# A change to a kernel

A Trainium2 kernel in raw Bass. Each change is traced through the code before it is run; then its result is given, and at the end why.

## The inputs

From the reference program:

~~~python
kernel_name = 'mk_gnn_resnorm_d2_gnn_r8_ce1a88'
~~~

The reference program's inputs, by name, type and shape:

~~~text
x: float32 [6250, 256]
src: int32 [206250]
dst: int32 [206250]
edge_attr_128: float32 [206250, 128]
edge_attr_64: float32 [206250, 64]
L0_gnn_W_message: float32 [320, 256]
L0_gnn_mlp_W0: float32 [256, 256]
L0_gnn_mlp_b0: float32 [256]
L0_gnn_mlp_W1: float32 [256, 256]
L0_gnn_mlp_b1: float32 [256]
L0_gnn_mlp_W2: float32 [256, 256]
L0_gnn_mlp_b2: float32 [256]
L0_gnn_ln_aggr_scale: float32 [256]
L0_gnn_ln_aggr_bias: float32 [256]
L0_gnn_ln_out_scale: float32 [256]
L0_gnn_ln_out_bias: float32 [256]
L1_gnn_w_W: float32 [256, 256]
L1_gnn_w_b: float32 [256]
L1_gnn_ew_W: float32 [128, 256]
L1_gnn_ew_b: float32 [256]
L1_gnn_a_W: float32 [768, 1]
L1_gnn_a_b: float32 [1]
~~~

## The kernel

This version passes the check below. Parts that the changes do not touch are left out, as marked.

~~~python
from contextlib import ExitStack
import concourse.bass as bass
from concourse import mybir
ALU = mybir.AluOpType
ACT = mybir.ActivationFunctionType
F32 = mybir.dt.float32
BF16 = mybir.dt.bfloat16
I32 = mybir.dt.int32
U32 = mybir.dt.uint32
U16 = mybir.dt.uint16
AX = mybir.AxisListType
P = 128
GROUPS = (7, 7, 7, 7, 6)
TURN = len(GROUPS)
CH = sum(GROUPS)
TOFF = tuple(sum(GROUPS[:u]) for u in range(TURN))
L = 16
U = 2
TILES = L * U
EB = 4
SUMS = (5, 5, 5, 4, 4, 4, 4, 4)
HR = 4
SA = sum(SUMS)
NB_SUMS = len(SUMS)
# ... lines 25 to 30 left out
def sizes(n_nodes, n_edges):
# ... lines 32 to 35 left out
    chunks = -(-used // SA)
    block_chunks = (used + blocks) // CH + blocks
    return dict(used=used, tiles=tiles, blocks=blocks, gp=-(-used // P), passes=passes, most_passes=max(chunks * blocks, passes) + 2,
                chunks=chunks, block_chunks=block_chunks, rec_tiles=block_chunks * CH + blocks, sum_tiles=used + SA)
def build(nc, a, n_nodes, n_edges):
# ... lines 41 to 60 left out
    assert RT + CH <= RC * P
# ... lines 62 to 74 left out
    with ExitStack() as top:
        def sb(name, shape, dt=F32, ctx=top):
            return ctx.enter_context(nc.sbuf_tensor(name, shape, dt))
        def sem(name, ctx=top):
            return ctx.enter_context(nc.semaphore(name))
# ... lines 80 to 89 left out
        opened = sem("opened")
        def wait_alone(eng, *waits):
            waits = [(on, eng.to_reg(count)) for on, count in waits]
            eng.wait_ge(opened, 1)
            for on, count in waits:
                eng.wait_ge(on, count)
# ... lines 96 to 151 left out
        with ExitStack() as ctx:
# ... lines 153 to 220 left out
            idx_in = stage_sem("idx_in")
# ... lines 222 to 249 left out
            def _(sp):
                sp.dma_start(dst_g[:], a["dst_groups"]).then_inc(idx_in, 16)
                sp.dma_start(dst_i[:], a["dst"]).then_inc(idx_in, 16)
                sp.dma_start(hi_i[:], a["src"]).then_inc(idx_in, 16)
                sp.dma_start(src_i[:], a["src"][:, 0:NTA]).then_inc(idx_in, 16)
# ... lines 255 to 257 left out
                for n, name in enumerate(("a_tgt", "a_nbr")):
# ... lines 259 to 279 left out
                for at, line in enumerate((block_i[:, 1:], tile_i, edges_i)):
# ... lines 281 to 301 left out
            def _(pe):
                for j, (g0, many) in enumerate(PIECES):
# ... lines 304 to 327 left out
            def _(act):
# ... lines 329 to 333 left out
                for j, (g0, many) in enumerate(PIECES):
# ... lines 335 to 343 left out
            def _(dve):
# ... lines 345 to 387 left out
                dve.wait_ge(idx_in, 4 * 16)
# ... lines 389 to 443 left out
                link(v.tensor_scalar(cnt[:, 0:NB], cnt[:, 0:NB], 1.0 / SA, (SA - 1) / (2.0 * SA), ALU.mult, ALU.add))
# ... lines 445 to 451 left out
                link(v.scalar_tensor_tensor(begin[:, 0:NB], first[:, 0:NB], -float(SA), lo[:], ALU.mult, ALU.add))
# ... lines 453 to 460 left out
                link(v.scalar_tensor_tensor(tile_p[:], pass_n[:], float(SA), tile_p[:], ALU.mult, ALU.add))
# ... lines 462 to 498 left out
                link(v.tensor_scalar(cnt[:, 0:NB], cnt[:, 0:NB], 1.0 / CH, (CH - 1) / (2.0 * CH), ALU.mult, ALU.add))
# ... lines 500 to 506 left out
                link(v.scalar_tensor_tensor(first[:, 0:NB], first[:, 0:NB], float(CH), iota_h[:, 0:NB], ALU.mult, ALU.add))
# ... lines 508 to 527 left out
                link(v.tensor_copy(q_start[:], most[:]))
                link(v.tensor_scalar(over[:], q_cum[:, NS - 1:NS], float(NS), None, ALU.is_gt))
                link(v.tensor_scalar(left[:], cnt_p[:], over[:, 0:1], None, ALU.mult))
                link(v.tensor_scalar(redo[:], over[:], float(NS - 1), 1.0, ALU.mult, ALU.add))
                dve.wait_ge(sums_ready, 1)
                link(v.tensor_copy(block_c[:], banks[2][:, 0:NCK + 1]))
                link(v.tensor_scalar(c_turns[:, 0:1], cum[:, NB - 1:NB], 2.0, None, ALU.max))
                link(v.tensor_scalar(c_turns[:, 1:2], cum[:, NB - 1:NB], 2.0, -1.0, ALU.max, ALU.add))
                link(v.tensor_copy(c_block[:], block_c[:]))
                link(v.scalar_tensor_tensor(c_tile[:], gnum_c[:, 0:NCK + 1], float(CH), block_c[:], ALU.mult, ALU.add))
                link(v.memset(c_go[:, 0:1], 0.0))
                link(v.tensor_tensor(c_go[:, 1:NCK + 1], block_c[:, 1:NCK + 1], block_c[:, 0:NCK], ALU.is_equal))
                link(v.tensor_scalar(c_low[:], c_go[:], 1.0, -LOWEST, ALU.subtract, ALU.mult))
                link(v.tensor_scalar(block_c[:], block_c[:], float(P), float(LAST_ROWS), ALU.mult, ALU.add))
                link(v.tensor_scalar(c_tail[:], block_c[:], float(n_nodes - (P - LAST_ROWS)), None, ALU.min))
        with ExitStack() as ctx:
            rows = sb("rows", [P, SA, W0], F32, ctx)
            hot = [sb(f"hot{u}", [P, max(SUMS), P], F32, ctx) for u in range(HR)]
            picked = [sb(f"picked{j}", [P, max(SUMS)], I32, ctx) for j in range(NB_SUMS)]
            rel = sb("rel", [P, SA], F32, ctx)
            base_cur = sb("base_cur", [P, 1], F32, ctx)
            go = sb("go", [P, 1], F32, ctx)
            feats = sb("feats", [P, 2 * EB * P], F32, ctx)
            unused = sb("unused", [P, EB, D + 2], BF16, ctx)
            r_cur = sb("r_cur", [P, TILES], F32, ctx)
            fold = sb("fold", [P, U, L // 2, NBP], BF16, ctx)
            starts = sb("starts", [P, U, NBP], BF16, ctx)
            not_after = sb("not_after", [P, L, L], BF16, ctx)
            parts = sb("parts", [P, TILES, NBP + L], BF16, ctx)
            HALF = (NBP + L) // 2
            half = sb("half", [P, TILES, HALF], BF16, ctx)
            assert HALF % 2 == 1
            few = sb("few", [P, TILES, HALF // 2 + 1], BF16, ctx)
            hb = sb("hb", [P, TILES, NBP], BF16, ctx)
            rank = sb("rank", [P, TILES], BF16, ctx)
            rank_two = sb("rank_two", [P, TILES, 2], BF16, ctx)
            key_two = sb("key_two", [P, 3, TILES, 2], BF16, ctx)
            r_two = sb("r_two", [P, 3, TILES, 2], BF16, ctx)
            slot = sb("slot", [P, TILES, P], BF16, ctx)
            tagged = sb("tagged", [P, TILES, 3, 2, NBP], BF16, ctx)
            sorted_bf = sb("sorted_bf", [P, 3, N2], BF16, ctx)
            r_rest = sb("r_rest", [P, TILES], F32, ctx)
            out_rows = [sb(f"out_rows{u}", [P, P], F32, ctx) for u in range(U)]
            at_now = [sb(f"at_now{u}", [P, 1], I32, ctx) for u in range(U)]
            x_blk = sb("x_blk", [P, D], F32, ctx)
            s_cur = sb("s_cur", [P, W0], F32, ctx)
            s_t = sb("s_t", [P, (KC + 1) * P], F32, ctx)
            u_n = sb("u_n", [P, D], F32, ctx)
            u2 = sb("u2", [P, D], F32, ctx)
            stats = sb("stats", [P, 6], F32, ctx)
            mv = sb("mv", [P, 2], F32, ctx)
            rstd = sb("rstd", [P, 1], F32, ctx)
            std = sb("std", [P, 1], F32, ctx)
            eps = [sb(f"eps{n}", [P, 1], F32, ctx) for n in range(3)]
            h_t = sb("h_t", [P, KC, P], F32, ctx)
            lifted = s_t[:, 0:KC * P].rearrange("p (c n) -> p c n", c=KC)
            x1_cur = u_n
            x1_t = h_t
            tab = sb("tab", [P, HW], F32, ctx)
            p_cur = sb("p_cur", [P, 1], F32, ctx)
            dve_done = sem("dve_done2", ctx)
            f_in = [sem(f"f_in{k}", ctx) for k in range(2)]
            x_in = [sem(f"x_in{j}", ctx) for j in range(NB_SUMS)]
            e_in = [sem(f"e_in{j}", ctx) for j in range(NB_SUMS)]
            o = {n: sem(n, ctx) for n in (
                "y_ready", "logit_ready", "hb_ready", "tri_ready", "tri_kept", "paired", "looked", "halved", "ranked",
                "slot_ready", "tagged_ready", "sorted", "rows_ready", "at_ready", "summed", "hot_ready",
                "picked_ready", "tot_ready", "base_ready", "rel_ready", "go_ready", "keys_ready", "folded", "packed", "turned", "parts_ready", "seeded", "primed")}
            rows_out = sem("rows_out", ctx)
            nx = {n: sem("n_" + n, ctx) for n in (
                "x", "s", "sps", "st", "agg", "h0", "h0ps", "h0t", "y0", "y1", "y2", "lift0", "lift1",
                "res0", "res1", "res2", "back", "x1", "x1ps", "x1t", "hid", "tab", "tab_out", "x1_out", "dve", "p", "var", "std", "root")}
            block = ctx.enter_context(nc.Block())
            TR, ND, YT = banks[7][:, 0:(KC + 1) * P], banks[7][:, 0:D], banks[7][:, D:2 * D]
            TRI = banks[4][:, 0:N2]
            LOGITS = (banks[0], banks[1], banks[2], banks[3], banks[6])
            RING = [b for many in (5, 4, 5, 4, 5, 4, 5) for b in range(many)]
            assert len(RING) == TILES
            SINCE = [next(n for n in range(1, TILES + 1) if RING[(kk - n) % TILES] == RING[kk]) for kk in range(TILES)]
            def logits_of(kk):
# ... lines 608 to 617 stand in the diff
            def block_at(eng, p):
                return eng.value_load(block_i[:, bass.ds(p, 1)], min_val=0, max_val=NB)
            def tile_at(eng, p):
                return eng.value_load(tile_i[:, bass.ds(p, 1)], min_val=0, max_val=USED)
            def edges_at(eng, p):
                return eng.value_load(edges_i[:, bass.ds(p, 1)], min_val=0, max_val=EP + 1)
            @block.sync
            def _(sp):
                def load_x(p):
                    sp.wait_ge(nx["x1"], p)
                    d = block_at(sp, p)
                    sp.dma_start(x_blk[:], a["x"][bass.ds(d * P, P), :]).then_inc(nx["x"], 16)
                n = count_of(sp)
                with passes_of(sp, 0, n) as p:
                    e = edges_at(sp, p)
                    t0 = tile_at(sp, p)
                    for c in range(TILES // EB):
                        sp.wait_ge(o["y_ready"], p * TILES + (c * EB - EB + Y0))
                        sp.dma_start(feats[:, c % 2 * EB * P:(c % 2 + 1) * EB * P],
                                     a["edge128"][:, bass.ds(e * (TILES * P) + c * EB * P, EB * P)]).then_inc(f_in[c % 2], 16)
                        j, at = c, STARTS[c]
                        sp.wait_ge(o["summed"], p * NB_SUMS + (j + 1))
                        sp.dma_start(rows[:, at:at + SUMS[j], D:W0], a["edge64"][:, bass.ds(t0 + at, SUMS[j]), :]).then_inc(e_in[j], 16)
                        if c == 0:
                            load_x(p)
                load_x(n)
                wait_alone(sp, (nx["tab_out"], n * 16 + 16))
            @block.gpsimd
            def _(pool):
                p_ = nc.gpsimd
                def write(p, u):
                    wait_alone(pool, (o["rows_ready"], p * U + (u + 1)), (o["at_ready"], p * U + (u + 1)), (rows_out, p * (U * 16) + u * 16))
                    pool.indirect_dma_start(out=recs, out_offset=bass.IndirectOffsetOnAxis(ap=at_now[u][0:N2, :].bitcast(U32), axis=0),
                                            in_=out_rows[u][0:N2, :], in_offset=None).then_inc(rows_out, 16)
                def gathers(p, *batches):
# ... lines 653 to 658 stand in the diff
                            ).then_inc(x_in[j], 16)
                for u in range(U):
                    p_.memset(out_rows[u][:], 0.0).then_inc(o["rows_ready"], 1)
                n = count_of(pool)
                with passes_of(pool, 0, n) as p:
                    gathers(p, 0)
                    write(p, 0)
                    gathers(p, 1, 2)
                    write(p, 1)
                    gathers(p, 3, 4, 5, 6, 7)
                for m in range(2):
                    for u in range(U):
                        write(n + m, u)
                pool.wait_ge(rows_out, n * (U * 16) + 2 * U * 16)
            @block.tensor
            def _(pe):
                mm = nc.tensor.matmul
                def edge(p, kk):
                    c = kk // EB
                    if kk % EB == 0:
                        pe.wait_ge(f_in[c % 2], p * (TILES // EB // 2 * 16) + (c // 2 + 1) * 16)
                    if kk % 2 == 0:
                        pe.wait_ge(o["seeded"], p * TILES + (kk + 2))
                    y = logits_of(kk)
                    f0 = kk % (2 * EB)
                    mm(y, feats[:, f0 * P:(f0 + 1) * P], w_edge[:], start=False, stop=True, skip_group_check=True
                       ).then_inc(o["y_ready"], 1)
                def add_rows(p, kk):
                    for s in range(SA):
                        if SUM_AT[s] != kk:
                            continue
                        j = BATCH[s]
                        if s == 0:
                            pe.wait_ge(nx["s"], p + 1)
                        if s == STARTS[j]:
                            size = SUMS[j] * 16
                            pe.wait_ge(x_in[j], p * size + size)
                            pe.wait_ge(e_in[j], p * 16 + 16)
                            pe.wait_ge(o["hot_ready"], p * NB_SUMS + (j + 1))
                        ins = mm(S_PS, hot[j % HR][:, s - STARTS[j], :], rows[:, s, :], start=(s == 0), stop=(s == SA - 1),
                                 skip_group_check=True)
                        if s == STARTS[j] + SUMS[j] - 1:
                            ins.then_inc(o["summed"], 1)
                def triangle(p):
                    pe.wait_ge(o["tot_ready"], p + 1)
                    pe.wait_ge(o["packed"], p * U + 1)
                    for n in range(2):
                        ins = mm(TRI, below_bf[:], fold[:, :, n, :], start=(n == 0), stop=(n == 1))
                    ins.then_inc(o["tri_ready"], 1)
                def sort(w, u, tiles, last=False):
                    if tiles[0] == 0:
                        if u == 0:
                            pe.wait_ge(o["slot_ready"], w * 4 + 4)
                            pe.wait_ge(o["tagged_ready"], w + 1)
                        pe.wait_ge(o["rows_ready"], w * U + (u + U))
                        if u == 1 and not last:
                            pe.wait_ge(o["tri_kept"], w + 1)
                    for t in tiles:
                        at = u * L + t
                        ins = mm(SORT, slot[:, at, :], tagged[:, at, :, :, :].rearrange("p n f b -> p (n f b)"), start=(t == 0),
                                 stop=(t == L - 1), skip_group_check=True)
                    if tiles[-1] == L - 1:
                        ins.then_inc(o["sorted"], 1)
                def turn_rows(w, u):
                    pe.wait_ge(o["packed"], w * U + (u + 1))
                    for n in range(3):
                        ins = mm(TURNED, sorted_bf[:, n, :], ident_bf[:], start=(n == 0), stop=(n == 2), skip_group_check=True)
                    ins.then_inc(o["turned"], 1)
                def turn_s(d):
                    pe.wait_ge(nx["s"], d + 1)
                    for c in range(KC):
                        nc.tensor.transpose(TR[:, c * P:(c + 1) * P], s_cur[:, c * P:(c + 1) * P], ident[:])
                    nc.tensor.transpose(TR[0:DE0, KC * P:(KC + 1) * P], s_cur[:, D:W0], ident[:]).then_inc(nx["sps"], 1)
                def messages(d):
                    pe.wait_ge(nx["st"], d + 1)
                    for c in range(KC):
                        mm(ND[:, 0:D], s_t[:, c * P:(c + 1) * P], w_msg[:, c, :], start=(c == 0), stop=False)
                    mm(ND[:, 0:D], s_t[0:DE0, KC * P:(KC + 1) * P], w_msg[0:DE0, KC, :], start=False,
                       stop=True).then_inc(nx["agg"], 1)
                def turn(out, src, done):
# ... lines 739 to 741 left out
                def layer(n, before):
                    def fn(d):
                        pe.wait_ge(nx[before], d + 1)
# ... lines 745 to 766 left out
                def body(p):
                    for kk in range(TILES):
                        edge(p, kk)
                        add_rows(p, kk)
                        for u, first in enumerate((4, 12)):
# ... lines 772 to 798 left out
            def _(act):
                s = nc.scalar
                AHEAD = 3
                def seed(p, kk):
                    act.wait_ge(o["logit_ready"], p * TILES + (kk - SINCE[kk % TILES] + 1 + LOG0))
# ... lines 804 to 815 left out
                def pick(p, j, tile):
                    if not isinstance(p, int):
                        act.wait_ge(o["summed"], p * NB_SUMS + (j + 1))
                    s.copy(picked[j][:, 0:SUMS[j]], src_i[:, bass.ds(tile + STARTS[j], SUMS[j])]).then_inc(o["picked_ready"], 1)
                SUM_KK = [SUM_AT[at] for at in STARTS]
                pick_at = {(SUM_KK[j + 1] + 2 if j + 1 < NB_SUMS else TILES - 1): j for j in range(NB_SUMS)}
# ... lines 822 to 885 left out
                for j in range(NB_SUMS):
# ... lines 887 to 914 left out
            def _(dve):
# ... lines 916 to 976 left out
                def split_logits(w, at):
                    wait_alone(dve, (o["logit_ready"], w * TILES + LOG0))
# ... lines 979 to 990 left out
                def edge(p, kk):
                    dve.wait_ge(o["y_ready"], p * TILES + (kk + 1 + Y0))
                    v.scalar_tensor_tensor(unused[:, kk % EB, :], logits_of(kk), 0.0, a_relu[:], ALU.max, ALU.mult,
# ... lines 994 to 996 left out
                def local(p, tile):
                    wait_alone(dve, (o["base_ready"], p + 1))
                    v.tensor_scalar(rel[:], dst_f[:, bass.ds(tile, SA)], base_cur[:, 0:1], None, ALU.subtract
# ... lines 1000 to 1003 left out
                def one_hot(p, j):
                    if not isinstance(p, int):
                        dve.wait_ge(o["summed"], p * NB_SUMS + (j - HR + 1 + SUM0))
                    shape = [P, SUMS[j], P]
                    at = STARTS[j]
                    v.tensor_tensor(hot[j % HR][:, 0:SUMS[j], :], iota[:].unsqueeze(1).to_broadcast(shape),
                                    rel[:, at:at + SUMS[j]].unsqueeze(2).to_broadcast(shape), ALU.is_equal).then_inc(o["hot_ready"], 1)
                def take_sums(p):
                    dve.wait_ge(o["summed"], p * NB_SUMS + (NB_SUMS + SUM0))
# ... lines 1013 to 1077 left out
                SUM_KK = [SUM_AT[s] for s in STARTS]
                hot_at = {SUM_KK[j - 2] + 1: j for j in range(2, NB_SUMS)}
# ... lines 1080 to 1126 left out
                dve.sem_inc(o["y_ready"], Y0)
                dve.sem_inc(o["logit_ready"], LOG0)
                dve.sem_inc(o["summed"], SUM0)
# ... lines 1130 to 1135 left out
                for n, e in enumerate((LN_EPS, LN_EPS, RES_EPS)):
# ... lines 1137 to 1217 left out
                    step(v.tensor_tensor(mine[:], upto[:, :, 1:L + 1].rearrange("p b t -> p t b"), hb[:], ALU.mult))
                    step(v.tensor_reduce(rank[:], mine[:], AX.X, ALU.add))
                    cells = [P, L, NB]
                    step(v.tensor_reduce(key_now[:], key[:, :, tiles].rearrange("p n t -> p t n"), AX.X, ALU.add))
                    step(v.tensor_tensor(tagged[:, :, 0, 0:NB], hb[:], key_now[:].unsqueeze(2).to_broadcast(cells), ALU.mult))
                    step(v.tensor_tensor(tagged[:, :, 1, 0:NB], hb[:], r_all[:, bass.ds(g * L + TILES, L)].unsqueeze(2).to_broadcast(cells),
                                         ALU.mult))
                    assert count[0] == NG_STEPS
                def q_now(g):
                    return dve.value_load(q_start[0:1, bass.ds(g, 1)], min_val=0, max_val=NS * (L + 1))
                def again(q):
                    wait_alone(dve, (sorted_ready, q + 1))
                    v.tensor_tensor(slot[:], iota_one[:].unsqueeze(1).to_broadcast([P, L, P]),
                                    rank[:].unsqueeze(2).to_broadcast([P, L, P]), ALU.is_equal).then_inc(slot_ready, 1)
                    wait_alone(dve, (slot_ready, q * 2 + 1))
                    v.tensor_scalar(rank[:], rank[:], -float(P), None, ALU.add).then_inc(slot_ready, 1)
                    wait_alone(dve, (slot_ready, q * 2 + 2))
                dve.sem_inc(sorted_ready, 1)
                dve.sem_inc(rows_ready, 1)
                redone(dve, group, again)
            @block.tensor
            def _(pe):
                mm = nc.tensor.matmul
                def group(g):
                    pe.wait_ge(found, g + 1)
                    for t in range(L):
                        ins = mm(TRI, below_bf[:], hb[:, t, :], start=(t == 0), stop=(t == L - 1))
                    ins.then_inc(tri_ready, 1)
                def again(q):
                    pe.wait_ge(slot_ready, q * 2 + 1)
                    pe.wait_ge(rows_ready, q + 1)
                    for t in range(L):
                        ins = mm(SORT, tagged[:, t, :, :].rearrange("p f b -> p (f b)"), slot[:, t, :], start=(t == 0),
                                 stop=(t == L - 1))
                    ins.then_inc(sorted_ready, 1)
                redone(pe, group, again)
            @block.scalar
            def _(act):
                s = nc.scalar
                def again(q):
                    act.wait_ge(sorted_ready, q + 2)
                    act.wait_ge(sent, q + 1)
                    s.copy(out_rows[0:N2, :], SORT).then_inc(rows_ready, 1)
                redone(act, lambda g: None, again)
            @block.gpsimd
            def _(pool):
                p = nc.gpsimd
                def group(g):
                    lo = pool.value_load(q_start[0:1, bass.ds(g, 1)], min_val=0, max_val=NS * (L + 1))
                    p.tensor_copy(rel[:], at_rel[:, bass.ds(g, 1)]).then_inc(place_step, 1)
                    p.tensor_copy(rem[:], left[:, bass.ds(g, 1)]).then_inc(place_step, 1)
                    wait_alone(pool, (place_step, g * 2 + lo * 6 + 2))
                def again(q, g):
                    def step(n, ins):
                        ins.then_inc(place_step, 1)
                        wait_alone(pool, (place_step, g * 2 + q * 6 + (2 + n)))
                    step(1, p.tensor_scalar(any_left[:], rem[:], 0.0, None, ALU.is_gt))
                    step(2, p.tensor_tensor(at_f[:], rel[:], any_left[:], ALU.mult))
                    step(3, p.tensor_tensor(at_f[:], at_f[:], dump[:], ALU.add))
                    step(4, p.tensor_scalar(rem[:], rem[:], -float(P), None, ALU.add))
                    step(5, p.tensor_scalar(rel[:], rel[:], float(P), None, ALU.add))
                    step(6, p.tensor_copy(at_now[:], at_f[:]))
                    wait_alone(pool, (rows_ready, q + 2))
                    pool.indirect_dma_start(out=recs, out_offset=bass.IndirectOffsetOnAxis(ap=at_now[0:N2, :].bitcast(U32), axis=0),
                                            in_=out_rows[0:N2, :], in_offset=None).then_inc(again_out, 16)
                    wait_alone(pool, (again_out, q * 16 + 16))
                    pool.sem_inc(sent, 1)
                pool.sem_inc(sent, 1)
                n = pool.value_load(redo[0:1, 0:1], min_val=1, max_val=NS)
                with pool.Fori(0, n) as g:
                    lo = pool.value_load(q_start[0:1, bass.ds(g, 1)], min_val=0, max_val=NS * (L + 1))
                    hi = pool.value_load(q_end[0:1, bass.ds(g, 1)], min_val=1, max_val=NS * (L + 1))
                    group(g)
                    with pool.Fori(lo, hi) as q:
                        again(q, g)
        mid.close()
        with ExitStack() as ctx:
            code_i = sb("code_i", [P, RC * P], I32, ctx)
            lane_f = sb("lane_f", [P, RC * P], F32, ctx)
            nbr_all = sb("nbr_all", [P, RC * P], I32, ctx)
# ... lines 1298 to 1303 stand in the diff
            iota_bf = sb("iota_bf", [P, P], BF16, ctx)
            w = sb("w", [P, CH, P], F32, ctx)
            m_diag = [sb(f"m_diag{u}", [P, P], F32, ctx) for u in range(2)]
            m_old = sb("m_old", [P, 1], F32, ctx)
            p_here = sb("p_here", [P, 1], F32, ctx)
            best = [sb(f"best{u}", [P, 1], F32, ctx) for u in range(TURN)]
            m_new = [sb(f"m_new{u}", [P, 1], F32, ctx) for u in range(TURN)]
            m_rest = [sb(f"m_rest{u}", [P, 1], F32, ctx) for u in range(TURN)]
            decay = [sb(f"decay{u}", [P, 1], F32, ctx) for u in range(TURN)]
            o_cur = sb("o_cur", [P, HW], F32, ctx)
            inv = sb("inv", [P, 1], F32, ctx)
            y_cur = sb("y_cur", [P, D], F32, ctx)
            x1_cur = sb("x1_cur", [P, D], F32, ctx)
            stats = sb("stats_f", [P, 6], F32, ctx)
            mv = sb("mv_f", [P, 2], F32, ctx)
            std = sb("std_f", [P, 1], F32, ctx)
            rstd = sb("rstd_f", [P, 1], F32, ctx)
            eps = sb("eps_f", [P, 1], F32, ctx)
            out_cur = sb("out_cur", [P, D], F32, ctx)
            T_PS, M_PS, O_PS = pairs[0:2], banks[4:6], banks[6:8]
            PIECE = min(4, RC)
            recs_in = [[sem(f"recs_in{n}{k}", ctx) for k in range(2)] for n in range(2)]
            split = sem("split", ctx)
            decoded = sem("decoded", ctx)
            flipped = sem("flipped", ctx)
            CHUNKS = [(0, 0, PIECE), (1, 0, PIECE)] + [(n, c, min(4, RC - c)) for n in range(2) for c in range(PIECE, RC, 4)]
            idx_in = [sem(f"idx_in{u}", ctx) for u in range(TURN)]
            nbr_in = [sem(f"nbr_in{u}", ctx) for u in range(TURN)]
            def sems(name):
                return [sem(f"{name}{u}", ctx) for u in range(TURN)]
            summed = sems("weighted")
            logit_ready = sems("lg_ready")
            x_ready = sems("x_ready")
            turned = sems("turned")
            max_steps = sems("max_steps")
            m_row = sems("m_row")
            decay_ready = sems("decay_ready")
            below_ready = sems("below_ready")
# ... lines 1342 to 1347 stand in the diff
            var_ready = sem("var_ready", ctx)
            std_ready = sem("std_ready", ctx)
            res_ready = sem("res_ready", ctx)
            tail_out = sem("tail_out", ctx)
            rows_done = sem("rows_done", ctx)
            block = ctx.enter_context(nc.Block())
            BEST, NEW, REST, DIAG = (4, 1), (4, 2), (4, 3), (4, 4)
            def back(i, u, n):
                return (i, u - n) if u >= n else (i - 1, u - n + TURN)
            def wait_group(eng, sems, i, u, n=0, step=(1, 1)):
                i, u = back(i, u, n)
                eng.wait_ge(sems[u], i * step[0] + step[1])
            def count_of(eng):
                return eng.value_load(c_turns[0:1, 0:1], min_val=2, max_val=NCK)
            def turns(eng, step):
                n = count_of(eng)
                last = eng.value_load(c_turns[0:1, 1:2], min_val=1, max_val=NCK)
                for u in range(TURN):
                    step(0, u, first=min(u, 2), ends=0)
                with passes_of(eng, 1, n) as i:
                    for u in range(TURN):
                        step(i, u, first=2, ends=0)
                for u in range(2):
                    step(last, TURN + u, first=2, ends=u + 1)
                return last
            def block_of(eng, i):
                return eng.value_load(c_block[0:1, bass.ds(i, 1)], min_val=0, max_val=NB)
            def tile_of(eng, i):
                return eng.value_load(c_tile[0:1, bass.ds(i, 1)], min_val=0, max_val=RT)
            def group(u):
                return slice(TOFF[u], TOFF[u] + GROUPS[u])
            @block.sync
            def _(sp):
                for k, (c0, c1) in enumerate(((0, PIECE), (PIECE, RC))):
                    for n in range(2):
                        whole = recs[n * SPAN:(n + 1) * SPAN, :].rearrange("(c p w) o -> p c (w o)", p=P, w=P)
                        sp.dma_start(staged[:, n, c0:c1, :], whole[:, c0:c1, :]).then_inc(recs_in[n][k], 16)
                sp.wait_ge(decoded, 1)
                n = count_of(sp)
                last = sp.value_load(c_turns[0:1, 1:2], min_val=1, max_val=NCK)
                def load_idx(i):
                    t = tile_of(sp, i)
                    for u in range(TURN):
                        wait_alone(sp, (nbr_in[u], i * (GROUPS[u] * 16)))
                        sp.dma_start(nbr_idx[u][:], nbr_all[:, bass.ds(t + TOFF[u], GROUPS[u])]).then_inc(idx_in[u], 16)
                def load_x1(i):
                    d = block_of(sp, i)
                    if not isinstance(i, int):
                        wait_alone(sp, (x1_used, i))
                    sp.dma_start(x1_cur[:], x1_rows[bass.ds(d * P, P), :]).then_inc(x1_in, 16)
                def store(i):
                    d = sp.value_load(c_block[0:1, bass.ds(i, 1)], min_val=0, max_val=NB - 1)
                    tail = sp.value_load(c_tail[0:1, bass.ds(i, 1)], min_val=0, max_val=n_nodes - (P - LAST_ROWS))
                    wait_alone(sp, (res_ready, i + 1), (rows_done, i * 16))
                    if LAST_ROWS < P:
                        sp.dma_start(a["out"][bass.ds(tail, P - LAST_ROWS), :], out_cur[LAST_ROWS:P, :]).then_inc(tail_out, 16)
                        wait_alone(sp, (tail_out, i * 16 + 16))
                    sp.dma_start(a["out"][bass.ds(d * P, LAST_ROWS), :], out_cur[0:LAST_ROWS, :]).then_inc(rows_done, 16)
                load_idx(1)
                load_x1(0)
                with passes_of(sp, 1, n) as i:
                    load_idx(i + 1)
                    load_x1(i)
                    store(i - 1)
                store(last)
                wait_alone(sp, (rows_done, n * 16))
                for u in range(TURN):
                    wait_alone(sp, (idx_in[u], n * 16 + 16))
            @block.gpsimd
            def _(pool):
# ... lines 1418 to 1429 stand in the diff
                def row(i, u):
                    wait_group(pe, max_steps, i, u, step=DIAG)
                    mm(M_PS[u % 2][:, 0:P], ones[:], m_diag[u % 2][:], start=True, stop=True).then_inc(m_row[u], 1)
                def turn(i, u, first):
                    wait_group(pe, x_ready, i, u)
                    if first >= 2:
                        wait_group(pe, max_steps, i, u, 2 if u else 1, BEST)
                    for k in range(GROUPS[u]):
                        ins = nc.tensor.transpose(T_PS[u % 2][:, k * P:(k + 1) * P], w[:, TOFF[u] + k, :], ident[:])
                    ins.then_inc(turned[u], 1)
                def weigh(i, u, first):
                    wait_group(pe, w_ready, i, u)
                    if first >= 2:
                        wait_group(pe, added, i, u, 2 if u else 1)
                    for k in range(GROUPS[u]):
                        ins = mm(O_PS[u % 2][:, 0:HW], w[:, TOFF[u] + k, :], nbr[:, TOFF[u] + k, :], start=(k == 0),
                                 stop=(k == GROUPS[u] - 1))
                    ins.then_inc(summed[u], 1)
                def step(i, u, first, ends):
                    if first >= 1 and ends < 2:
                        row(*back(i, u, 1))
                    if not ends:
                        turn(i, u, 2 if not isinstance(i, int) else u)
                    if first >= 1 and ends < 2:
                        bi, bu = back(i, u, 1)
                        weigh(bi, bu, 2 if not isinstance(i, int) else bu)
                for j, (n, c, many) in enumerate(CHUNKS):
                    pe.wait_ge(recs_in[n][0 if c == 0 else 1], 16)
                    if j >= 8:
                        pe.wait_ge(split, j - 7)
                    for k in range(many):
                        ins = nc.tensor.transpose(banks[j % 8][:, k * P:(k + 1) * P], staged[:, n, c + k, :], ident[:])
                    ins.then_inc(flipped, 1)
                pe.wait_ge(split, len(CHUNKS))
                turns(pe, step)
            @block.scalar
            def _(act):
                s = nc.scalar
                def place_logits(i, u):
                    wait_group(act, logit_ready, i, u)
                    act.wait_ge(summed[u], i)
                    for k in range(GROUPS[u]):
                        ins = s.activation(w[:, TOFF[u] + k, :], off[:, TOFF[u] + k, :], ACT.Identity,
                                           bias=logit[u][:, k:k + 1])
                    ins.then_inc(x_ready[u], 1)
                def decays(i, u):
                    wait_group(act, max_steps, i, u, step=NEW)
                    former = m_new[u - 1] if u else m_old
                    s.activation(decay[u][:], m_new[u][:], ACT.Exp, scale=-1.0, bias=former[:, 0:1]).then_inc(decay_ready[u], 1)
                def weights(i, u):
                    wait_group(act, below_ready, i, u)
                    s.activation(w[:, group(u), :], w[:, group(u), :], ACT.Exp).then_inc(w_ready[u], 1)
                def deviation(i):
                    act.wait_ge(var_ready, i + 1)
                    s.activation(std[:], mv[:, 1:2], ACT.Sqrt, bias=eps[:, 0:1]).then_inc(std_ready, 1)
                def step(i, u, first, ends):
                    if not ends:
                        place_logits(i, u)
                    if first >= 1 and ends < 2:
                        decays(*back(i, u, 1))
                        weights(*back(i, u, 1))
                    if u == 3 and not isinstance(i, int):
                        deviation(i - 1)
                last = turns(act, step)
                deviation(last)
            @block.vector
            def _(dve):
                v = nc.vector
                v.memset(m_new[TURN - 1][:], LOWEST)
                v.memset(o_cur[:], 0.0)
                v.memset(eps[:], RES_EPS)
                v.tensor_copy(iota_bf[:], iota_one[:])
                for j, (n, c, many) in enumerate(CHUNKS):
                    dve.wait_ge(flipped, j + 1)
                    v.tensor_copy((code_i, r_at)[n][:, c * P:(c + many) * P], banks[j % 8][:, 0:many * P]).then_inc(split, 1)
                    if j == 0:
                        dve.wait_ge(split, 1)
                        for u in range(TURN):
                            v.tensor_scalar(nbr_idx[u][:], code_i[:, group(u)], DST - 1, None, ALU.bitwise_and).then_inc(idx_in[u], 16)
                dve.wait_ge(split, len(CHUNKS))
# ... lines 1510 to 1515 left out
                def begin(i):
# ... lines 1517 to 1521 left out
                    v.scalar_tensor_tensor(m_old[:], m_new[TURN - 1][:], go, low, ALU.mult, ALU.add).then_inc(begun, 1)
                    v.tensor_copy(p_here[:], p_all[:, bass.ds(d, 1)]).then_inc(begun, 1)
                    wait_alone(dve, (begun, i * 2 + 2))
                def mask(i, u, t):
                    dve.wait_ge(x_ready[u], i)
                    for k in range(GROUPS[u]):
                        v.tensor_scalar(off[:, TOFF[u] + k, :], iota_bf[:], lane_f[:, bass.ds(t + (TOFF[u] + k), 1)], MASKED,
                                        ALU.not_equal, ALU.mult)
                def logits(i, u, t):
                    dve.wait_ge(nbr_in[u], (i + 1) * (GROUPS[u] * 16))
                    v.tensor_tensor(logit[u][:], r_at[:, bass.ds(t + TOFF[u], GROUPS[u])],
# ... lines 1533 to 1549 left out
                def add(i, u, first):
                    wait_group(dve, summed, i, u)
# ... lines 1552 to 1560 left out
                def scale(i):
                    wait_group(dve, added, i, TURN - 1)
# ... lines 1563 to 1615 left out
    ins = dict(
        x=np.pad(f["x"], ((0, none + P - n_nodes), (0, 0))),
        src=lanes(f["src"]),
        dst=lanes(f["dst"]),
        dst_groups=tiles.reshape(P, z["gp"], P),
        edge64=np.ascontiguousarray(e64.reshape(z["sum_tiles"], P, -1).transpose(1, 0, 2)),
# ... lines 1622 to 1634 left out
        ins[n] = f[f"L0_gnn_ln_{n}"].reshape(1, -1)
# ... lines 1636 to 1649 left out
~~~

## The check

Each version is built for the chip and then run in the instruction-level simulator with its race detector on. The run must end, and the outputs must be finite and agree with the reference within bounds. A version can fail by a data race, a semaphore race, a deadlock, NaN or inf, wrong values, a read of memory that it has not written, or a refusal by the build. The simulator fills memory that was never written with NaN and refuses most reads of bytes that still belong to an earlier tile.

## Change 1, to the kernel above

~~~diff
--- before.py
+++ after.py
@@ -608,10 +608,11 @@
                 return LOGITS[RING[kk % TILES]][:, 0:D + 2]
             SORT, TURNED, S_PS = banks[4][:, 0:3 * N2], banks[4][0:N2, 3 * N2:3 * N2 + P], banks[5][:, 0:W0]
             assert 3 * N2 + P <= 512
-            Y0, LOG0, SUM0 = 2 * EB, max(n - kk for kk, n in enumerate(SINCE)), NB_SUMS
+            Y0, LOG0, SUM0 = TILES, max(n - kk for kk, n in enumerate(SINCE)), NB_SUMS
             STARTS = [sum(SUMS[:j]) for j in range(NB_SUMS)]
             BATCH = [j for j, n in enumerate(SUMS) for _ in range(n)]
             FIRST, LAST = 3, 30
+            GATHER_AT = [11 + s * (TILES - 1) // SA for s in range(SA)]
             SUM_AT = [FIRST + s * (LAST - FIRST + 1) // SA for s in range(SA)]
             def count_of(eng):
                 return eng.value_load(passes[0:1, 0:1], min_val=EP, max_val=NPM - 1)
@@ -653,6 +654,7 @@
                     for j in batches:
                         wait_alone(pool, (o["picked_ready"], p * NB_SUMS + (j + 1)), (o["summed"], p * NB_SUMS + (j + 1)))
                         for s in range(SUMS[j]):
+                            wait_alone(pool, (o["y_ready"], p * TILES + GATHER_AT[STARTS[j] + s]))
                             pool.indirect_dma_start(
                                 out=rows[:, STARTS[j] + s, 0:D], out_offset=None, in_=a["x"],
                                 in_offset=bass.IndirectOffsetOnAxis(ap=picked[j][:, s:s + 1].bitcast(U32), axis=0),
@@ -1298,6 +1300,7 @@
             r_at = sb("r_at", [P, RC * P], F32, ctx)
             staged = sb("staged", [P, 2, RC, P], F32, ctx)
             nbr = sb("nbr", [P, CH, HW], F32, ctx)
+            apart = sb("apart_f", [P, CH, 2], F32, ctx)
             nbr_idx = [sb(f"nbr_idx{u}", [P, GROUPS[u]], I32, ctx) for u in range(TURN)]
             logit = [sb(f"logit{u}", [P, GROUPS[u]], F32, ctx) for u in range(TURN)]
             off = sb("off", [P, CH, P], BF16, ctx)
@@ -1342,6 +1345,7 @@
             w_ready = sems("w_ready")
             added = sems("added")
             begun = sem("begun", ctx)
+            set_apart = sem("set_apart", ctx)
             bent = sem("bent_f", ctx)
             x1_in = sem("x1_in", ctx)
             x1_used = sem("x1_used", ctx)
@@ -1418,12 +1422,15 @@
                 n = count_of(pool)
                 with passes_of(pool, 0, n) as i:
                     for u in range(TURN):
+                        wait_alone(pool, (idx_in[u], i * 16 + 16), (summed[u], i), (set_apart, i * TURN + u))
                         for k in range(GROUPS[u]):
-                            wait_alone(pool, (idx_in[u], i * 16 + 16), (summed[u], i))
                             pool.indirect_dma_start(
                                 out=nbr[:, TOFF[u] + k, :], out_offset=None, in_=nodetab,
                                 in_offset=bass.IndirectOffsetOnAxis(ap=nbr_idx[u][:, k:k + 1].bitcast(U32), axis=0),
                             ).then_inc(nbr_in[u], 16)
+                            nc.gpsimd.memset(apart[:, TOFF[u] + k, 0:1], 0.0)
+                            ins = nc.gpsimd.memset(apart[:, TOFF[u] + k, 1:2], 0.0)
+                        ins.then_inc(set_apart, 1)
             @block.tensor
             def _(pe):
                 mm = nc.tensor.matmul
~~~

### Trace

1. The diff in order.
   - `Y0` goes from 8 to `TILES` (32), so the `y_ready` offset moves. `GATHER_AT` is new, with 34 entries.
   - `gathers` gains one `y_ready` wait per row gather on Pool.
   - `apart` [128, 31, 2] F32 is new in the last stage.
   - Semaphore `set_apart` is new.
   - In Pool's last loop the waits move from per `k` to per group, and `set_apart` is added. Two memsets follow each gather, and the group's last memset increments.

2. `Y0`. DVE runs `dve.sem_inc(o["y_ready"], Y0)`, and PE adds one per `edge`. After edge kk of pass p the value is 32 + 32p + kk + 1. DVE waits `p * TILES + (kk + 1 + Y0)`, the same number. Sync waits `p * TILES + (c * EB - EB + Y0)`: c=0 gives 28, c=1 gives 32, c=2 gives 36 (edge 3 done, chunk 0 of `feats` free), c=7 gives 56 (edge 23, chunk 5 free). In pass 1, c=0 needs 60, meaning edge 27, so chunk 6 is free. The reuse distance is unchanged.

3. Can PE increments and the initial 32 meet a wait in either order? PE's first edge waits `f_in[0]`. That DMA waits for `y_ready` of 28, which only the `sem_inc` can supply because PE has issued no edge. Hence 32 always precedes PE's first increment. Pool's pass-0 waits of 11 to 32 are met by the `sem_inc` alone, and 33 to 41 by PE's in-order completions.

4. `GATHER_AT[s] = 11 + s*31//34`: s=0 gives 11, s=4 gives 14, s=14 gives 23, s=18 gives 27, s=33 gives 11+30 = 41. Does PE wait for a gather that waits for a later edge? At `add_rows(p, kk)` PE has issued edge kk, so the count will be 32+32p+kk+1. Batch 0 starts at kk=3: 36 against 14. Batch 3 starts at s=15, kk = 3+420//34 = 15: 48 against 27. Batch 7 starts at s=30, kk = 27: 60 against 41. Each is already covered. In the last pass the largest need is 32(n-1)+41, below the final 32n+32.

5. Does the delayed Pool stream block `write`? `write(p, 0)` follows s=4, edge count 14 of pass p-1. `write(p, 1)` follows s=14, edge count 23 of pass p-1. With two initial `rows_ready` increments, `write(p, u)` needs the copy of window p-1. The next copy into `out_rows[u]` belongs to window p. The lines placing that copy are left out, but `sort` is driven from `body(p)` and the trailing writes run to n+1. This fits window p in pass p, after both writes are reachable. Batch 7 of pass p ends by edge count 9 of pass p, before the next pass's first threshold of 11. No cycle appears.

6. Are picked indices or `rows` overwritten early? The `picked_ready` and `summed` waits remain ahead of the gathers. An extra wait only delays them, and PE still requires all `SUMS[j] * 16` in `x_in[j]`.

7. Registers: `wait_alone` makes one count register per call, now 34 more sites in the loop. The last stage already made 31 calls with two such counts each in a loop body, using the same helper. Register use there exceeds the addition.

8. Last stage. The condition `idx_in[u] >= 16i+16, summed[u] >= i` does not depend on k, so testing it once ahead of all k guards the same `nbr_idx[u]` reads and `nbr` writes. `load_idx` still waits for the full `nbr_in[u]` before replacing indices.

9. `set_apart`: waits are 0, 1, 2, 3, 4 in turn 0, then 5 at i=1, u=0. Each completed group adds one, so each wait needs only earlier groups; at i=n-1, u=4 it needs 5n-1. It is incremented by Pool alone.

10. Memsets: only the last per group increments. Are earlier ones ordered against next turn's writes of the same bytes? The Trainium skill's GPSIMD reference gives each Q7 core its own 16 partitions and has it finish its share before starting the next instruction, while semaphore completion joins all cores. These memsets touch the same partitions on the same core, so the last completion covers them. `apart` is never read, and the SBUF target with F32 zero is legal for Pool. Indices reach 25+5 = 30 and column 1, inside bounds. Growth is 248 bytes per partition; the total cannot be formed. This stage has about 76 printed local semaphores, and one more gives no overflow in view.

11. The riskiest access is the late row gather of batch 7. `x_in[j]` guards its data, and 41 against 60 closes its progress. The memsets touch private bytes. The forecast is that the version passes, with residual risk in omitted copy placement and space.

Verdict before the run: it passes the check (chance of passing: 90 in 100).

### Result

The version passed the check. It also gave the right result on a Trainium2 chip.

## Why change 1 passed

A near version failed with a semaphore race:

~~~text
SemaphoreRace: Pool (I-1106) waits for semaphore $104 x_in0 >= 16, which can be met by Pool (I-1095) (incremented it to 16) and also by Pool (I-1098) (incremented it to 32): on hardware the wait may pass after either.
~~~

From that version to this one (the hunks that bear on the fault; 3 others are left out):

~~~diff
--- before.py
+++ after.py
@@ -609,9 +609,9 @@
             SORT, TURNED, S_PS = banks[4][:, 0:3 * N2], banks[4][0:N2, 3 * N2:3 * N2 + P], banks[5][:, 0:W0]
             assert 3 * N2 + P <= 512
-            Y0, LOG0, SUM0 = 2 * EB, max(n - kk for kk, n in enumerate(SINCE)), NB_SUMS
+            Y0, LOG0, SUM0 = TILES, max(n - kk for kk, n in enumerate(SINCE)), NB_SUMS
             STARTS = [sum(SUMS[:j]) for j in range(NB_SUMS)]
             BATCH = [j for j, n in enumerate(SUMS) for _ in range(n)]
             FIRST, LAST = 3, 30
-            IN_FLIGHT = 2
+            GATHER_AT = [11 + s * (TILES - 1) // SA for s in range(SA)]
             SUM_AT = [FIRST + s * (LAST - FIRST + 1) // SA for s in range(SA)]
             def count_of(eng):
@@ -651,14 +651,9 @@
                     pool.indirect_dma_start(out=recs, out_offset=bass.IndirectOffsetOnAxis(ap=at_now[u][0:N2, :].bitcast(U32), axis=0),
                                             in_=out_rows[u][0:N2, :], in_offset=None).then_inc(rows_out, 16)
-                def landed(p, s):
-                    j = BATCH[s]
-                    wait_alone(pool, (x_in[j], p * (SUMS[j] * 16) + (s - STARTS[j] + 1) * 16))
                 def gathers(p, *batches):
                     for j in batches:
                         wait_alone(pool, (o["picked_ready"], p * NB_SUMS + (j + 1)), (o["summed"], p * NB_SUMS + (j + 1)))
                         for s in range(SUMS[j]):
-                            before = STARTS[j] + s - IN_FLIGHT
-                            if before >= 0:
-                                landed(p, before)
+                            wait_alone(pool, (o["y_ready"], p * TILES + GATHER_AT[STARTS[j] + s]))
                             pool.indirect_dma_start(
                                 out=rows[:, STARTS[j] + s, 0:D], out_offset=None, in_=a["x"],
~~~

The easiest place to break was the pacing of Pool's row gathers. Each now waits on `o["y_ready"]`, and the batch semaphore `x_in[j]` is read only by PE, for `p * size + size` with `size = SUMS[j] * 16`. That value needs every gather of the batch, so no single completion can stand in for another.

The near version paced with `landed`. Before the third gather, with `IN_FLIGHT = 2`, Pool waited `x_in0 >= 16` while the first two gathers of batch 0 could both be in flight on that semaphore. The message names these: I-1106 waits, and I-1095 (to 16) or I-1098 (to 32) can meet it. The deciding rule is in the message. The Trainium skill's DMA page agrees: two DMAs in flight sharing a semaphore can fill an intermediate count early.

The replacement must also make progress. PE's matmul increments complete in program order, and `Y0 = TILES` puts the count at 32 + 32p + kk + 1 after edge kk. Batch 7 is needed at kk = 27 (count 60 in pass 0) and its last gather asks for 41. With the old `Y0` of 8 PE would not get that far: at kk = 3, where it needs batch 0, the count would be 12, short of the 14 that the batch's last gather asks for, so PE and Pool would block each other (not run).

The trace in hindsight. The forecast was right. Steps 4 and 6 decided it, though the trace never raised the shared-completion question that the near version answers.

False counts:
- Step 1, "34 entries" and "[128, 31, 2]": `SA` is 35 and `CH` is 34.
- Step 4, "11 + s*31//34": the divisor is 35, so s=18 gives 26, s=33 gives 40, and the last, s=34, gives 41. "Batch 7 starts at s=30": it starts at 31, still at kk = 27. Batch 3's comparison is 48 against 26.
- Step 7, "34 more sites" and "31 calls": 35 and 34.
- Step 10, "25+5 = 30" and "248 bytes": 28+5 = 33 and 272 bytes.

Step 5 rested on left-out copy placement and steps 7 and 10 on unshown register and space totals; the pass settles these for this build.

To carry over. When gathers sharing one completion semaphore are throttled, check that no wait uses an intermediate count while a later gather that is not ordered after the counted ones may be in flight. If another engine's progress count paces them instead, check its starting offset against the point where that engine needs the last gather.
